# Gated edge convolution, GRU node update and equivariant tensor-product message passing

A Trainium2 kernel in raw Bass, and a series of changes to it. Each change is traced through the code, then its result is given.

The program runs as a chain of blocks: `node_tables` normalises the nodes, builds two lookup tables and prepares edge directions and radial functions, then `gated_edges`, `gru_nodes`, `tensor_edges` and `output_nodes` follow. Node work goes through `over_quads` in quads of 512 nodes, with integer steps at both ends and a `Fori` loop between them; edge work goes in groups of 512 edges through rings of buffers. Source rows are fetched by indirect DMA, and sums over edges are collected in the SBUF tensor `agg`. Every engine has its own program, and explicit semaphores with counted waits order them, including the reuse of buffers such as the two halves of `emb`. In `output_nodes`, the scalar and vector engines copy the two halves of `agg` into `sums`, the tensor engine multiplies them by `w_out`, and the vector engine adds `nodes`.

## The inputs

The reference program's inputs, by name, type and shape:

~~~text
x: float32 [12500, 128]
src: int32 [200000]
dst: int32 [200000]
edge_attr_3: float32 [200000, 3]
edge_attr_64: float32 [200000, 64]
edge_weight: float32 [200000]
L0_gnn_W1: float32 [320, 128]
L0_gnn_b1: float32 [128]
L0_gnn_ln_g: float32 [128]
L0_gnn_ln_b: float32 [128]
L0_gnn_W2: float32 [128, 128]
L0_gnn_b2: float32 [128]
L0_gnn_gate_w: float32 [64, 1]
L0_gnn_gate_b: float32 [1]
L0_gnn_W_ih: float32 [384, 128]
L0_gnn_b_ih: float32 [384]
L0_gnn_W_hh: float32 [384, 128]
L0_gnn_b_hh: float32 [384]
L1_gnn_W_up0: float32 [32, 32]
L1_gnn_W_up1: float32 [32, 32]
L1_gnn_mlp_w0: float32 [8, 64]
L1_gnn_mlp_b0: float32 [64]
L1_gnn_mlp_w1: float32 [64, 64]
L1_gnn_mlp_b1: float32 [64]
L1_gnn_mlp_w2: float32 [64, 128]
L1_gnn_mlp_b2: float32 [128]
L1_gnn_W_out0: float32 [64, 32]
L1_gnn_W_out1: float32 [64, 32]
~~~

## The kernel

This version passes the check below. Parts that the changes do not touch are left out, as marked.

~~~python
import concourse.bass as bass
from concourse import mybir
from contextlib import ExitStack
import math
F32 = mybir.dt.float32
BF16 = mybir.dt.bfloat16
I32 = mybir.dt.int32
ALU = mybir.AluOpType
ACT = mybir.ActivationFunctionType
AX = mybir.AxisListType
P = 128
D = 128
ED = 64
TILES = 4
GROUP = TILES * P
QUAD = 4 * P
SLOTS = 4
UNROLL = 8
BATCH = 4
SUM_LAG = 6
MUL = 32
NB = 8
HID = 64
MSG = 9 * MUL
EPS = 1e-5
SQ3 = 3.0 ** 0.5
SPLITS = 3
def tile_offset(i):
    return (i % 2) * (GROUP // 2) + (i // 2) * P
def reached(step, n):
    return not isinstance(step, int) or step >= n
def layout(N, E):
    NP = -(-(N + 1 + P) // QUAD) * QUAD
    NG = -(-E // GROUP)
    NG = -(-NG // UNROLL) * UNROLL
    windows = N // P + 1
    J = -(-(NG * windows + UNROLL) // P)
    return NP, NG, J
def program(nc, io, N, E):
    NP, NG, J = layout(N, E)
    dram = {}
    def scratch(name, shape, dt):
        dram[name] = nc.dram_tensor(name, shape, dt).ap()
# ... lines 44 to 56 left out
    with ExitStack() as ctx:
        def sb(name, shape, dt):
            return ctx.enter_context(nc.sbuf_tensor(name, shape, dt))
        keep = {
# ... lines 61 to 65 left out
            "meta_in": [ctx.enter_context(nc.semaphore(f"meta_in{u}")) for u in range(UNROLL)],
            "edge_in": [ctx.enter_context(nc.semaphore(f"edge_in{u}")) for u in range(UNROLL)],
            "gathered": [ctx.enter_context(nc.semaphore(f"gathered{u}")) for u in range(UNROLL)],
            "base_in": [ctx.enter_context(nc.semaphore(f"base_in{b}")) for b in range(UNROLL // BATCH)],
            "started": ctx.enter_context(nc.semaphore("started")),
# ... lines 71 to 77 left out
def node_tables(nc, io, dram, keep, NP, NG, J):
    agg, nodes, iota, ident, eps, ctl = (keep[k] for k in ("agg", "nodes", "iota", "ident", "eps", "ctl"))
    PG = NG // BATCH
    C = NG * GROUP // P
    NQ = NP // QUAD
    LAG, PEEL = 6, 12
    with ExitStack() as ctx:
        def sb(name, shape, dt):
            return ctx.enter_context(nc.sbuf_tensor("tables_" + name, shape, dt))
        def pb(name):
            return ctx.enter_context(nc.psum_tensor("tables_" + name, [P, 4, D], F32))
        def sem(name):
            return ctx.enter_context(nc.semaphore("tables_" + name))
# ... lines 91 to 135 left out
        stored = [sem(f"stored{s}") for s in range(SLOTS)]
        joining = sem("joining")
        measured, moments, scaled, normed_s, turned, hT_ready = (sem(n) for n in (
            "measured", "moments", "scaled", "normed", "turned", "hT_ready"))
        kept, multiplied, a_ready = sem("kept"), sem("multiplied"), sem("a_ready")
        part0, rest0, part1, part2 = (sem(n) for n in ("part0", "rest0", "part1", "part2"))
        dst_in, edges_in = sem("dst_in"), sem("edges_in")
        spans_out, spans_in, steps_out, steps_in = (sem(n) for n in ("spans_out", "spans_in", "steps_out", "steps_in"))
        spans, listing, listed, items, iotas = (sem(n) for n in ("spans", "listing", "listed", "items", "iotas"))
        numbered = sem("numbered")
        squared, summed, rooted, inverted, unit = (sem(n) for n in ("squared", "summed", "rooted", "inverted", "unit"))
        clipped, shifted, bell = sem("clipped"), sem("shifted"), sem("bell")
        items_out, y_out = sem("items_out"), sem("y_out")
        emb_out = [sem("emb_out0"), sem("emb_out1")]
        block = ctx.enter_context(nc.Block())
        def after(q, n):
            return isinstance(q, int) and q == n
        @block.sync
        def _(sp):
            sp.dma_start(dst_rows, io["dst_flat"].rearrange("a (p q e) -> (a p) q e", p=PG, q=BATCH)).then_inc(dst_in, 16)
            sp.dma_start(wab[:], io["w1_nodes"]).then_inc(w_in, 16)
            sp.dma_start(b1[:, 0, :], io["b1"].broadcast_to([P, D])).then_inc(w_in, 16)
            sp.dma_start(gate_b[:], io["gate_b"].broadcast_to([P, 1])).then_inc(w_in, 16)
            sp.dma_start(ident[:], io["ident"]).then_inc(w_in, 16)
            def step(q, s):
                if has_quad(q, NQ):
                    if reached(q, SLOTS):
                        sp.wait_ge(normed_s, q - SLOTS + 1)
                    sp.dma_start(x[:, s], quad_rows(io["x"], q)).then_inc(x_in[s], 16)
                if has_quad(q - LAG, NQ):
                    r, z = q - LAG, (s - LAG) % SLOTS
                    sp.wait_ge(a_ready, r + 1)
                    sp.dma_start(quad_rows(dram["a_table"], r), a_out[:, z]).then_inc(stored[z], 16)
                    sp.wait_ge(part2, r + 1)
                    sp.dma_start(quad_rows(dram["b_table"], r), b_out[:, z].rearrange("p t k d -> p t (k d)")).then_inc(stored[z], 16)
                if after(q, 3):
                    sp.wait_ge(spans, 1)
                    sp.dma_start(dram["group_lo"].rearrange("a (p q) -> (a p) q", p=PG), lo4[:]).then_inc(spans_out, 16)
                    sp.dma_start(dram["group_extra"].rearrange("a (p q) -> (a p) q", p=PG), extra4[:]).then_inc(spans_out, 16)
                    sp.wait_ge(spans_out, 32)
                    sp.dma_start(lo_row[:], dram["group_lo"]).then_inc(spans_in, 16)
                    sp.dma_start(extra_row[:], dram["group_extra"]).then_inc(spans_in, 16)
                    sp.dma_start(lo0[:], dram["group_lo"][:, 0:1].broadcast_to([P, 1])).then_inc(spans_in, 16)
                if after(q, 6):
                    sp.wait_ge(listed, 1)
                    sp.dma_start(dram["group_end"], end_row[:]).then_inc(steps_out, 16)
                    sp.dma_start(dram["group_step"], step_row[:]).then_inc(steps_out, 16)
                if after(q, 8):
                    sp.wait_ge(iotas, 1)
                    sp.wait_ge(steps_out, 32)
                    several = sp.value_load(ctl[0:1, 1:2], min_val=0, max_val=1)
                    with sp.If(several == 0):
                        sp.dma_start(dram["item_group"][:, 0:NG], group_row[:]).then_inc(items_out, 16)
                        sp.dma_start(dram["item_base"][:, 0:NG], lo_row[:]).then_inc(items_out, 16)
                        sp.dma_start(dram["sum_base"][:, SUM_LAG:SUM_LAG + NG], lo_row[:]).then_inc(items_out, 16)
                        sp.dma_start(dram["item_base_f"][:, 0:NG], work_row[:]).then_inc(items_out, 16)
                    sp.dma_start(dram["sum_base"][:, 0:SUM_LAG], first[:]).then_inc(items_out, 16)
# ... lines 193 to 205 left out
            for out in emb_out:
                sp.wait_ge(out, 16 * NB // 2)
            for s in range(SLOTS):
                if NQ > s:
                    sp.wait_ge(stored[s], 32 * ((NQ - s - 1) // SLOTS + 1))
        @block.vector
        def _(dve):
# ... lines 213 to 224 left out
            then(nc.vector.tensor_tensor(span4[:], hi4[:], lo4[:], ALU.subtract))
            nc.vector.tensor_scalar(extra4[:], span4[:], P.bit_length() - 1, None, ALU.arith_shift_right).then_inc(spans, 1)
            dve.wait_ge(w_in, 64)
            nc.vector.tensor_reduce(means[:, 0:2], wab[:], AX.X, ALU.add)
            nc.vector.tensor_reduce(means[:, 2:3], b1[:], AX.X, ALU.add).then_inc(chain, 1)
            dve.wait_ge(chain, 1)
            nc.vector.tensor_scalar(means[:], means[:], 1.0 / D, None, ALU.mult).then_inc(chain, 1)
            dve.wait_ge(chain, 2)
            for k in range(2):
# ... lines 234 to 240 left out
            def step(q, s):
# ... lines 242 to 269 left out
                if has_quad(q - 1, NQ):
                    r, z, v = q - 1, (s - 1) % SLOTS, (s - 1) % 2
                    dve.wait_ge(scaled, 2 * r + 2)
                    if reached(r, 2):
                        dve.wait_ge(turned, r - 1)
                    for t in range(4):
                        last = nc.vector.tensor_scalar(normed[:, v, t, :], x[:, z, t, :], mv[:, v, t, 0:1], rstd[:, v, t:t + 1],
                                                       ALU.subtract, ALU.mult)
                    last.then_inc(normed_s, 1)
                if after(q, 1):
                    dve.wait_ge(edges_in, 32)
                    nc.vector.tensor_scalar(far, dist, 1.0, 4.0, ALU.is_gt, ALU.mult).then_inc(clipped, 1)
                    dve.wait_ge(clipped, 1)
                    nc.vector.tensor_scalar(dist, dist, 0.0, 1.0, ALU.max, ALU.min).then_inc(clipped, 1)
                    dve.wait_ge(clipped, 2)
                    nc.vector.tensor_tensor(dist, dist, far, ALU.add).then_inc(clipped, 1)
                if after(q, 2):
                    dve.wait_ge(spans_in, 48)
                    then(nc.vector.tensor_scalar(work_row[:], extra_row[:], 1.0, None, ALU.add))
# ... lines 289 to 296 left out
                    nc.vector.tensor_scalar(ctl[0:1, 0:1], total[0:1, 0:1], UNROLL.bit_length() - 1, None, ALU.arith_shift_right)
                    then(nc.vector.tensor_scalar(ctl[0:1, 1:2], end_row[0:1, NG - 1:NG], float(NG), None, ALU.is_gt))
                    nc.vector.memset(ctl[0:1, 2:4], 0).then_inc(listed, 1)
                if after(q, 6):
                    dve.wait_ge(rooted, 1)
                    nc.vector.tensor_scalar(norm, norm, 1e-12, 1.0 / SQ3, ALU.add, ALU.mult).then_inc(inverted, 1)
                    dve.wait_ge(inverted, 1)
                    nc.vector.reciprocal(norm, norm).then_inc(inverted, 1)
            over_quads(dve, step, NQ, LAG, PEEL)
            several = dve.value_load(ctl[0:1, 1:2], min_val=0, max_val=1)
            with dve.If(several == 1):
                dve.wait_ge(steps_in, 32)
                dve.wait_ge(numbered, 1)
                nc.vector.memset(group_of, 0.0)
                nc.vector.tensor_scalar(base_of, slot, float(P), lo0[:, 0:1], ALU.mult, ALU.add).then_inc(listing, 1)
                dve.wait_ge(listing, done[0] + 1)
                with dve.Fori(0, NG) as g:
                    nc.vector.tensor_scalar(passed, slot, end_all[:, bass.ds(g, 1)], step_all[:, bass.ds(g, 1)],
                                            ALU.is_ge, ALU.mult)
# ... lines 316 to 321 left out
                nc.vector.tensor_scalar(live, slot, end_all[:, NG - 1:NG], None, ALU.is_lt)
                nc.vector.tensor_scalar(base_of, base_of, -float(NP - P), None, ALU.add).then_inc(listing, 1)
                dve.wait_ge(listing, summed_all + 1)
                nc.vector.tensor_tensor(group_int, group_of, live, ALU.mult)
                nc.vector.tensor_tensor(base_of, base_of, live, ALU.mult).then_inc(listing, 1)
                dve.wait_ge(listing, summed_all + 2)
                nc.vector.tensor_scalar(base_int, base_of, float(NP - P), None, ALU.add)
                nc.vector.tensor_scalar(base_f, base_of, float(NP - P), None, ALU.add).then_inc(listing, 1)
                dve.wait_ge(listing, summed_all + 3)
                dve.sem_inc(items, 1)
        @block.scalar
        def _(act):
            nc.scalar.preload_act_table_set("natural_log_exp_and_others")
            act.wait_ge(spans, 1)
            def step(q, s):
# ... lines 337 to 346 left out
                if has_quad(q, NQ):
                    v = s % 2
                    act.wait_ge(moments, q + 1)
                    nc.scalar.activation(rstd[:, v], mv[:, v, :, 1], ACT.Ln, bias=keep["eps"][:]).then_inc(scaled, 1)
                    act.wait_ge(scaled, 2 * q + 1)
                    nc.scalar.activation(rstd[:, v], rstd[:, v], ACT.Exp, scale=-0.5).then_inc(scaled, 1)
                if has_quad(q - 1, NQ):
                    r, v = q - 1, (s - 1) % 2
# ... lines 355 to 358 left out
                    act.wait_ge(hT_ready, r + 1)
                    nc.scalar.copy(nodes[:, bass.ds(r * QUAD, QUAD)], hT[:, v]).then_inc(kept, 1)
                if after(q, 0):
                    act.dma_start(dist, io["edge_dist"]).then_inc(edges_in, 16)
                    act.dma_start(vec, io["edge_vec"]).then_inc(edges_in, 16)
                if after(q, 2):
                    act.wait_ge(edges_in, 32)
                    for k, square in enumerate((emb[:, 0, :], emb[:, 1, :], norm)):
                        last = nc.scalar.activation(square, vec[:, :, k], ACT.Square)
                    last.then_inc(squared, 1)
                if after(q, 4):
                    act.wait_ge(summed, 2)
                    nc.scalar.activation(norm, norm, ACT.Sqrt).then_inc(rooted, 1)
                    nc.scalar.preload_act_table_set("natural_log_exp_and_others")
                    act.wait_ge(clipped, 3)
                    act.wait_ge(iotas, 1)
                for b in range(NB):
                    if after(q, max(4, 3 + b)):
                        if b >= 2:
                            act.wait_ge(emb_out[b % 2], 16 * (b // 2))
                        nc.scalar.activation(emb[:, b % 2, :], dist, ACT.Square, bias=centers[:, b:b + 1],
                                             scale=float(NB - 1)).then_inc(shifted, 1)
                        act.wait_ge(shifted, b + 1)
                        nc.scalar.activation(emb[:, b % 2, :], emb[:, b % 2, :], ACT.Exp, bias=log_height[:], scale=-0.5).then_inc(bell, 1)
                        act.wait_ge(bell, b + 1)
                        act.dma_start(dram["emb_edges"][b:b + 1, :].rearrange("a (p c) -> (a p) c", p=P),
                                      emb[:, b % 2, :]).then_inc(emb_out[b % 2], 16)
            over_quads(act, step, NQ, LAG, PEEL)
        @block.gpsimd
        def _(pool):
            nc.gpsimd.iota(group_row[:], [[1, NG]], base=0, channel_multiplier=0)
            nc.gpsimd.iota(centers[:], [[-1, NB]], base=0, channel_multiplier=0, allow_small_or_imprecise_dtypes=True)
            nc.gpsimd.iota(iota[:], [[1, P]], base=0, channel_multiplier=0,
                           allow_small_or_imprecise_dtypes=True).then_inc(iotas, 1)
            nc.gpsimd.memset(agg[:, 0, :], 0.0).then_inc(zeroed, 1)
            def step(q, s):
                if has_quad(q - 5, NQ):
                    r, z = q - 5, (s - 5) % SLOTS
                    pool.wait_ge(part1, r + 1)
                    nc.gpsimd.tensor_tensor(b_out[:, z, :, 2, :], rest[:, z], b_out[:, z, :, 1, :], ALU.subtract).then_inc(part2, 1)
                if after(q, 2):
                    pool.wait_ge(squared, 1)
                    nc.gpsimd.tensor_tensor(norm, norm, emb[:, 0, :], ALU.add).then_inc(summed, 1)
                    pool.wait_ge(summed, 1)
                    nc.gpsimd.tensor_tensor(norm, norm, emb[:, 1, :], ALU.add).then_inc(summed, 1)
                if after(q, 7):
                    pool.wait_ge(inverted, 2)
                    nc.gpsimd.tensor_tensor(vec, vec, norm.unsqueeze(2).broadcast_to([P, C, 3]), ALU.mult).then_inc(unit, 1)
                    pool.wait_ge(unit, 1)
                    pool.dma_start(dram["y_edges"], vec.rearrange("p c k -> p (c k)")).then_inc(y_out, 16)
                if after(q, PEEL - 1):
                    pool.wait_ge(y_out, 16)
                    for out in emb_out:
                        pool.wait_ge(out, 16 * NB // 2)
                    nc.gpsimd.memset(agg[:, 1, :], 0.0).then_inc(zeroed, 1)
            over_quads(pool, step, NQ, LAG, PEEL)
            pool.wait_ge(normed_s, NQ)
            nc.gpsimd.iota(slot, [[1, J]], base=0, channel_multiplier=J, allow_small_or_imprecise_dtypes=True).then_inc(numbered, 1)
            pool.wait_ge(numbered, 1)
            pool.wait_ge(zeroed, 2)
        @block.tensor
        def _(pe):
            def step(q, s):
                if has_quad(q - 2, NQ):
                    r, v = q - 2, s % 2
                    pe.wait_ge(hT_ready, r + 1)
                    if reached(r, 2):
                        pe.wait_ge(a_ready, r - 1)
                        pe.wait_ge(rest0, r - 1)
                    for k, out in enumerate((a_ps[v], b_ps[v])):
                        for t in range(4):
                            last = nc.tensor.matmul(out[:, t, :], hT[:, v, t * P:(t + 1) * P], wab[:, k, :], start=True, stop=True)
                    last.then_inc(multiplied, 1)
                if has_quad(q - 1, NQ):
                    r, v = q - 1, (s - 1) % 2
                    pe.wait_ge(normed_s, r + 1)
                    if reached(r, 2):
                        pe.wait_ge(hT_ready, r - 1)
                    for t in range(4):
                        last = nc.tensor.transpose(hT_ps[v][:, t, :], normed[:, v, t, :], ident[:])
                    last.then_inc(turned, 1)
            pe.wait_ge(centred, 1)
            over_quads(pe, step, NQ, LAG, PEEL)
# ... lines 442 to 453 left out
def over_quads(eng, step, NQ, lag, peel):
    first, end = peel // SLOTS, NQ // SLOTS
    for q in range(min(peel, NQ + lag)):
        step(q, q % SLOTS)
    if end > first:
        with eng.Fori(first, end) as k:
            for s in range(SLOTS):
                step(k * SLOTS + s, s)
    for q in range(max(peel, end * SLOTS), NQ + lag):
        step(q, q % SLOTS)
def quad_use(q, s):
    return q // SLOTS + 1 if isinstance(q, int) else (q - s) // SLOTS + 1
def has_quad(q, NQ):
    return not isinstance(q, int) or 0 <= q < NQ
# ... lines 468 to 471 left out
def gated_edges(nc, io, dram, keep, NP, NG, J):
    agg, iota, ident, ctl = keep["agg"], keep["iota"], keep["ident"], keep["ctl"]
    PRE = D + 1
    MIN_PASSES, MAX_PASSES = NG // UNROLL, P * J // UNROLL
    with ExitStack() as ctx:
        def sb(name, shape, dt):
            return ctx.enter_context(nc.sbuf_tensor("gated_" + name, shape, dt))
        def pb(name, shape):
            return ctx.enter_context(nc.psum_tensor("gated_" + name, shape, F32))
        def sem(name):
            return ctx.enter_context(nc.semaphore("gated_" + name))
# ... lines 483 to 512 left out
        def _(sp):
            passes = sp.value_load(ctl[0:1, 0:1], min_val=MIN_PASSES - 1, max_val=MAX_PASSES - 1) + 1
            loaded = {}
            def step(w, u, drained):
                if u == 0:
                    loaded["group"] = load_pass(nc, mybir.EngineType.SP, dram["item_group"], w, UNROLL, NG - 1)
                    loaded["base"] = load_pass(nc, mybir.EngineType.SP, dram["item_base"], w, UNROLL, NP - P)
                g, first = loaded["group"][u], loaded["base"][u]
                if u % BATCH == 0:
                    if reached(w, UNROLL):
                        sp.wait_ge(by_edge_built, w - UNROLL + BATCH)
                    sp.dma_start(base[:, u:u + BATCH],
                                 dram["item_base_f"][0:1, bass.ds(w, BATCH)].broadcast_to([P, BATCH])).then_inc(base_in[u // BATCH], 16)
                if reached(w, UNROLL):
                    sp.wait_ge(pre_summed, w - UNROLL + 1)
                sp.dma_start(meta[:, u], io["meta"][bass.ds(g, 1)].rearrange("a p k -> (a p) k")).then_inc(meta_in[u], 16)
                sp.dma_start(feat[:, u], io["edge_feat"][bass.ds(g, 1)].rearrange("a p k -> (a p) k")).then_inc(edge_in[u], 16)
                if reached(w, BATCH):
                    sp.wait_ge(pre_mm, w - BATCH + 1)
                sp.dma_start(b_win[:, u % BATCH], dram["b_table"][bass.ds(first, P), :]).then_inc(edge_in[u], 16)
            over_items(sp, step, passes, 0)
        @block.gpsimd
        def _(pool):
            passes = pool.value_load(ctl[0:1, 0:1], min_val=MIN_PASSES - 1, max_val=MAX_PASSES - 1) + 1
            def step(w, u, drained):
                pool.wait_ge(meta_in[u], 16 * use(w, u))
                if reached(w, UNROLL):
                    pool.wait_ge(pre_summed, w - UNROLL + 1)
                pool.sem_inc(started, 1)
                for i in range(TILES):
                    nc.gpsimd.indirect_dma_start(
                        gath[:, u, i, :], None, dram["a_table"],
                        bass.IndirectOffsetOnAxis(ap=meta[:, u, i:i + 1], axis=0)).then_inc(gathered[u], 16)
            over_items(pool, step, passes, 0)
        @block.tensor
# ... lines 548 to 590 left out
        def _(dve):
            passes = dve.value_load(ctl[0:1, 0:1], min_val=MIN_PASSES - 1, max_val=MAX_PASSES - 1) + 1
            dve.wait_ge(w_in, 48)
            nc.vector.tensor_reduce(w_mean[:], w_edge[:, :, 0:D], AX.X, ALU.add).then_inc(chain, 1)
            dve.wait_ge(chain, 1)
            nc.vector.tensor_scalar(w_mean[:], w_mean[:], 1.0 / D, None, ALU.mult).then_inc(chain, 1)
            dve.wait_ge(chain, 2)
            for half in range(2):
# ... lines 599 to 690 left out
def gru_nodes(nc, io, dram, keep, NP):
    agg, ident, nodes = keep["agg"], keep["ident"], keep["nodes"]
    NQ = NP // QUAD
    UP = 1.0 / float(MUL) ** 0.5
    GRU_LAG, GRU_PEEL, UP_LAG, UP_PEEL = 4, 8, 2, 4
    with ExitStack() as ctx:
        def sb(name, shape, dt):
            return ctx.enter_context(nc.sbuf_tensor("gru_" + name, shape, dt))
        def pb(name):
            return ctx.enter_context(nc.psum_tensor("gru_" + name, [P, QUAD], F32))
        def sem(name):
            return ctx.enter_context(nc.semaphore("gru_" + name))
# ... lines 703 to 741 left out
        def _(sp):
            for tile, name in ((w2, "w2"), (b2, "b2"), (w_ih, "w_ih"), (w_hh, "w_hh")):
                sp.dma_start(tile[:], io[name]).then_inc(w_in, 16)
            def gru_step(q, s):
                if has_quad(q, NQ):
                    if reached(q, SLOTS):
                        sp.wait_ge(x1_ready, q - SLOTS + 1)
                    sp.dma_start(x[:, s], quad_rows(io["x"], q)).then_inc(x_in[s], 16)
            def up_step(q, s):
                if has_quad(q - 2, NQ):
                    r, z = q - 2, (s - 2) % SLOTS
                    sp.wait_ge(u_ready, r + 1)
                    sp.dma_start(quad_rows(dram["u_table"], r), up[:, z]).then_inc(u_stored[z], 16)
            over_quads(sp, gru_step, NQ, 0, GRU_PEEL)
            over_quads(sp, up_step, NQ, UP_LAG, UP_PEEL)
            for s in range(SLOTS):
                if NQ > s:
                    sp.wait_ge(u_stored[s], 16 * ((NQ - s - 1) // SLOTS + 1))
# ... lines 760 to 846 left out
        def _(pool):
            def gru_step(q, s):
                if has_quad(q - 2, NQ):
                    r, v = q - 2, s % 2
                    pool.wait_ge(diff, r + 1)
                    nc.gpsimd.tensor_tensor(oT[:, v], oT[:, v], zT[:, v], ALU.mult).then_inc(mixed, 1)
                    pool.wait_ge(mixed, 2 * r + 1)
                    nc.gpsimd.tensor_tensor(oT[:, v], oT[:, v], nT[:, v], ALU.add).then_inc(mixed, 1)
            over_quads(pool, gru_step, NQ, GRU_LAG, GRU_PEEL)
            pool.wait_ge(m_copied, NQ)
            nc.gpsimd.memset(agg[:], 0.0).then_inc(cleared, 1)
            pool.wait_ge(cleared, 1)
        @block.vector
        def _(dve):
            dve.wait_ge(w_in, 16 * 7)
            nc.vector.tensor_tensor(b_sum[:], b_ih[:], b_hh[:], ALU.add).then_inc(biases, 1)
            def gru_step(q, s):
# ... lines 864 to 898 left out
                if has_quad(q - 4, NQ):
                    r, v = q - 4, s % 2
                    dve.wait_ge(moments, r + 1)
                    nc.vector.tensor_copy(mv_all[:, bass.ds(4 * r, 4), :], mv[:, v]).then_inc(noted, 1)
                if has_quad(q - 1, NQ):
                    r, v = q - 1, (s - 1) % 2
# ... lines 905 to 908 left out
                    nc.vector.scalar_tensor_tensor(out=nT[:, v], in0=n_ps[:], scalar=b_hh[:, 2:3], in1=rT[:],
                                                   op0=ALU.add, op1=ALU.mult).then_inc(n_in, 1)
                    dve.wait_ge(n_in, 2 * r + 1)
                    nc.vector.tensor_tensor(nT[:, v], nT[:, v], i_ps[:], ALU.add).then_inc(n_in, 1)
# ... lines 913 to 928 left out
def tensor_edges(nc, io, dram, keep, NP, NG, J):
    agg, iota, ctl = keep["agg"], keep["iota"], keep["ctl"]
    MIN_PASSES, MAX_PASSES = NG // UNROLL, P * J // UNROLL
    HALF = GROUP // 2
    KIN = 2 * NB
    VEC = slice(MUL, 4 * MUL)
    with ExitStack() as ctx:
        def sb(name, shape, dt):
            return ctx.enter_context(nc.sbuf_tensor("tensor_" + name, shape, dt))
        def pb(name, shape):
            return ctx.enter_context(nc.psum_tensor("tensor_" + name, shape, F32))
        def sem(name):
            return ctx.enter_context(nc.semaphore("tensor_" + name))
# ... lines 942 to 973 left out
        def _(sp):
            passes = sp.value_load(ctl[0:1, 0:1], min_val=MIN_PASSES - 1, max_val=MAX_PASSES - 1) + 1
            loaded = {}
            def step(w, u, drained):
                if u == 0:
                    loaded["group"] = load_pass(nc, mybir.EngineType.SP, dram["item_group"], w, UNROLL, NG - 1)
                g = loaded["group"][u]
                if u % BATCH == 0:
                    if reached(w, UNROLL):
                        sp.wait_ge(built, w - UNROLL + BATCH)
                    sp.dma_start(base[:, u:u + BATCH],
                                 dram["item_base_f"][0:1, bass.ds(w, BATCH)].broadcast_to([P, BATCH])).then_inc(base_in[u // BATCH], 16)
                if reached(w, UNROLL):
                    sp.wait_ge(msg_ready, w - UNROLL + 1)
                sp.dma_start(meta[:, u], io["meta"][bass.ds(g, 1)].rearrange("a p k -> (a p) k")).then_inc(meta_in[u], 16)
                if isinstance(w, int) and w == 0:
                    sp.wait_ge(cleared, 1)
                sp.dma_start(y[:, u].rearrange("p i k -> p (i k)"),
                             dram["y_edges"][:, bass.ds(g * (TILES * 3), TILES * 3)]).then_inc(edge_in[u], 16)
                for half in range(2):
                    sp.dma_start(emb[half * NB:(half + 1) * NB, u],
                                 dram["emb_edges"][:, bass.ds(g * GROUP + half * HALF, HALF)]).then_inc(edge_in[u], 16)
            over_items(sp, step, passes, 0)
        @block.gpsimd
        def _(pool):
            passes = pool.value_load(ctl[0:1, 0:1], min_val=MIN_PASSES - 1, max_val=MAX_PASSES - 1) + 1
            meta_before = pool.snap(16 * passes)
            def step(w, u, drained):
                pool.wait_ge(meta_in[u], 16 * use(w, u) + meta_before)
                if reached(w, UNROLL):
                    pool.wait_ge(msg_ready, w - UNROLL + 1)
                pool.sem_inc(started, 1)
                for i in range(TILES):
                    nc.gpsimd.indirect_dma_start(
                        gath[:, u, i, :], None, dram["u_table"],
                        bass.IndirectOffsetOnAxis(ap=meta[:, u, i:i + 1], axis=0)).then_inc(gathered[u], 16)
            over_items(pool, step, passes, 0)
        @block.tensor
        def _(pe):
            passes = pe.value_load(ctl[0:1, 0:1], min_val=MIN_PASSES - 1, max_val=MAX_PASSES - 1) + 1
            edges_before = pe.snap(32 * passes)
            pe.wait_ge(ready, 1)
            pe.wait_ge(w_in, 16 * 6)
            def step(w, u, drained):
                if stage(w, drained, 2):
# ... lines 1019 to 1028 left out
                if stage(w, drained, 0):
                    pe.wait_ge(edge_in[u], 48 * use(w, u) + edges_before)
                    if reached(w, 1):
                        pe.wait_ge(h0_ready, w)
                    nc.tensor.matmul(h0_ps[:, 0:HALF], mlp0[:], emb[:, u], start=True, stop=True).then_inc(h0_mm, 1)
                if stage(w, drained, 1):
                    r, v = w - 1, (u + 1) % 2
                    pe.wait_ge(h0_ready, r + 1)
                    if reached(r, 1):
                        pe.wait_ge(h1_ready, r)
                    nc.tensor.matmul(h1_ps[:, 0:HALF], mlp1[:], h0[:, v], start=True, stop=True).then_inc(h1_mm, 1)
                if stage(w, drained, 4):
                    r, v, a = w - 4, u % 2, u % 4
# ... lines 1042 to 1052 left out
        def _(act):
            for tile, name in ((mlp0, "mlp0"), (mlp1, "mlp1"), (mlp2, "mlp2"), (bias0, "mlp_b0"), (bias1, "mlp_b1"), (bias2, "mlp_b2")):
                act.dma_start(tile[:], io[name]).then_inc(w_in, 16)
            passes = act.value_load(ctl[0:1, 0:1], min_val=MIN_PASSES - 1, max_val=MAX_PASSES - 1) + 1
            act.wait_ge(w_in, 16 * 6)
            def step(w, u, drained):
                if stage(w, drained, 0):
                    v = u % 2
                    act.wait_ge(h0_mm, w + 1)
                    if reached(w, 2):
                        act.wait_ge(h1_mm, w - 1)
                    nc.scalar.activation(h0[:, v], h0_ps[:, 0:HALF], ACT.Silu, bias=bias0[:]).then_inc(h0_ready, 1)
                if stage(w, drained, 1):
                    r, v = w - 1, (u + 1) % 2
                    act.wait_ge(h1_mm, r + 1)
                    if reached(r, 2):
                        act.wait_ge(w_mm, r - 1)
                    nc.scalar.activation(h1[:, v], h1_ps[:, 0:HALF], ACT.Silu, bias=bias1[:]).then_inc(h1_ready, 1)
            over_items(act, step, passes, 1)
        @block.vector
        def _(dve):
# ... lines 1074 to 1076 left out
            gathers_before = dve.snap(16 * TILES * passes)
            nc.vector.memset(emb[:], 0.0).then_inc(cleared, 1)
            nc.vector.memset(ones[:], 1.0)
            dve.wait_ge(w_in, 16 * 6)
            nc.vector.tensor_copy(bias2_part[:, 0, :], bias2[:]).then_inc(split, 1)
            dve.wait_ge(split, 1)
# ... lines 1083 to 1090 left out
            def step(w, u, drained):
# ... lines 1092 to 1101 left out
                if stage(w, drained, 3):
# ... lines 1103 to 1117 left out
                    nc.vector.tensor_tensor(prod[:], vec, y[:, z].unsqueeze(3).broadcast_to([P, TILES, 3, MUL]),
                                            ALU.mult).then_inc(prods, 1)
                    dve.wait_ge(w_mm, r + 1)
                    nc.vector.tensor_tensor(m[:, :, 0:2 * MUL].rearrange("p i (j k) -> p i j k", j=2),
                                            wt[:, :, 0:2 * MUL].rearrange("p i (j k) -> p i j k", j=2),
                                            g[:, :, 0:MUL].unsqueeze(2).broadcast_to([P, TILES, 2, MUL]), ALU.mult).then_inc(scal, 1)
                    dve.wait_ge(prods, r + 1)
                    if reached(r, 1):
                        dve.wait_ge(msg_ready, r)
                    nc.vector.tensor_reduce(dot[:], prod[:].rearrange("p i c k -> p i k c"), AX.X, ALU.add).then_inc(dots, 1)
                    by_component = m[:, :, 3 * MUL:9 * MUL].rearrange("p i (c j k) -> p i j c k", c=3, j=2)
                    nc.vector.tensor_tensor(by_component[:, :, 0], vec,
                                            wt[:, :, 3 * MUL:4 * MUL].unsqueeze(2).broadcast_to([P, TILES, 3, MUL]), ALU.mult)
                    dve.wait_ge(scal, r + 1)
                    nc.vector.tensor_tensor(by_component[:, :, 1],
                                            m[:, :, 0:MUL].unsqueeze(2).broadcast_to([P, TILES, 3, MUL]),
                                            y[:, z].unsqueeze(3).broadcast_to([P, TILES, 3, MUL]), ALU.mult)
                    dve.wait_ge(dots, r + 1)
                    nc.vector.scalar_tensor_tensor(out=m[:, :, 2 * MUL:3 * MUL], in0=dot[:], scalar=1.0 / SQ3,
                                                   in1=wt[:, :, 2 * MUL:3 * MUL], op0=ALU.mult, op1=ALU.mult).then_inc(msg_ready, 1)
            over_items(dve, step, passes, SUM_LAG)
def output_nodes(nc, io, dram, keep, NP):
    agg, nodes = keep["agg"], keep["nodes"]
    NQ = NP // QUAD
    LAG, PEEL = 3, 4
    SCALE = 1.0 / (float(2 * MUL) ** 0.5 * 16.0)
    with ExitStack() as ctx:
        def sb(name, shape, dt):
            return ctx.enter_context(nc.sbuf_tensor("final_" + name, shape, dt))
        def sem(name):
            return ctx.enter_context(nc.semaphore("final_" + name))
        w_out = sb("w_out", [P, 2, D // 2], F32)
        sums = sb("sums", [P, SLOTS, 2, QUAD], F32)
        out = sb("out", [P, SLOTS, QUAD], F32)
        out_ps = [ctx.enter_context(nc.psum_tensor(f"final_out_ps{i}", [P, QUAD], F32)) for i in range(SLOTS)]
        w_in = sem("w_in")
        stored = [sem(f"stored{s}") for s in range(SLOTS)]
        copied = [sem("copied0"), sem("copied1")]
        scaled, out_mm, out_ready = sem("scaled"), sem("out_mm"), sem("out_ready")
        block = ctx.enter_context(nc.Block())
        @block.sync
        def _(sp):
            sp.dma_start(w_out[:], io["w_out"]).then_inc(w_in, 16)
            def step(q, s):
                if has_quad(q - 3, NQ):
                    r, z = q - 3, (s - 3) % SLOTS
                    sp.wait_ge(out_ready, r + 1)
                    sp.dma_start(quad_rows(io["out"], r), out[:, z].rearrange("p (t d) -> p t d", d=D)).then_inc(stored[z], 16)
            over_quads(sp, step, NQ, LAG, PEEL)
            for s in range(SLOTS):
                if NQ > s:
                    sp.wait_ge(stored[s], 16 * ((NQ - s - 1) // SLOTS + 1))
        @block.scalar
        def _(act):
            def step(q, s):
                if has_quad(q, NQ):
                    if reached(q, SLOTS):
                        act.wait_ge(out_mm, q - SLOTS + 1)
                    nc.scalar.copy(sums[:, s, 0], agg[:, 0, bass.ds(q * QUAD, QUAD)]).then_inc(copied[0], 1)
            over_quads(act, step, NQ, LAG, PEEL)
        @block.tensor
        def _(pe):
            pe.wait_ge(scaled, 1)
            def step(q, s):
                if has_quad(q - 1, NQ):
                    r, z = q - 1, (s - 1) % SLOTS
                    for c in range(2):
                        pe.wait_ge(copied[c], r + 1)
                    if reached(r, SLOTS):
                        pe.wait_ge(out_ready, r - SLOTS + 1)
                    for t in range(4):
                        for c in range(2):
                            last = nc.tensor.matmul(out_ps[z][:, t * P + c * D // 2:t * P + (c + 1) * D // 2],
                                                    sums[:, z, c, t * P:(t + 1) * P], w_out[:, c, :], start=True, stop=True)
                    last.then_inc(out_mm, 1)
            over_quads(pe, step, NQ, LAG, PEEL)
        @block.vector
        def _(dve):
            dve.wait_ge(w_in, 16)
            nc.vector.tensor_scalar(w_out[:], w_out[:], SCALE, None, ALU.mult).then_inc(scaled, 1)
            def step(q, s):
                if has_quad(q, NQ):
                    if reached(q, SLOTS):
                        dve.wait_ge(out_mm, q - SLOTS + 1)
                    nc.vector.tensor_copy(sums[:, s, 1], agg[:, 1, bass.ds(q * QUAD, QUAD)]).then_inc(copied[1], 1)
                if has_quad(q - 2, NQ):
                    r, z = q - 2, (s - 2) % SLOTS
                    dve.wait_ge(out_mm, r + 1)
                    if reached(r, SLOTS):
                        dve.wait_ge(stored[z], 16 * (quad_use(r, z) - 1))
                    new, sums_out = (y.rearrange("p (t d) -> p t d", t=4) for y in (out[:, z], out_ps[z][:]))
                    old = nodes[:, bass.ds(r * QUAD, QUAD)].rearrange("p (t d) -> p t d", t=4)
                    nc.vector.tensor_tensor(new[:, :, 0:MUL], sums_out[:, :, 0:MUL], old[:, :, 0:MUL], ALU.add)
                    nc.vector.tensor_tensor(new[:, :, MUL:D].rearrange("p t (k c) -> p t c k", c=3),
                                            sums_out[:, :, MUL:D].rearrange("p t (c k) -> p t c k", c=3),
                                            old[:, :, MUL:D].rearrange("p t (k c) -> p t c k", c=3), ALU.add).then_inc(out_ready, 1)
            over_quads(dve, step, NQ, LAG, PEEL)
def kernel(**inputs):
    import numpy as np
    import concourse.bacc as bacc
    from concourse.bass_utils import run_bass_kernel_spmd
    a = {k: np.asarray(v) for k, v in inputs.items()}
    N, E = a["x"].shape[0], a["src"].shape[0]
    NP, NG, J = layout(N, E)
    EP = NG * GROUP
# ... lines 1223 to 1226 left out
    def by_tile(edges):
        v = edges.reshape(NG, 2, 2, P, -1)
        return np.ascontiguousarray(v.transpose(0, 3, 2, 1, 4)).reshape(NG, P, TILES, -1)
# ... lines 1230 to 1239 left out
    b3 = a["L1_gnn_mlp_b2"].reshape(4, MUL)[order].reshape(D)
    for half in range(2):
        w1_edges[half, :, half, 0:D] = w1[2 * D:]
        w1_edges[half, :, half, D] = a["L0_gnn_gate_w"][:, 0]
        mlp0[half * NB:(half + 1) * NB, half] = a["L1_gnn_mlp_w0"]
        mlp1[half, :, half] = a["L1_gnn_mlp_w1"]
        mlp2[half, :, half] = w3
    w_up = np.zeros((D, 4, MUL), f32)
    w_up[0:MUL, 0] = a["L1_gnn_W_up0"]
    w_out = np.zeros((2, 2, 2, MUL, 2, MUL), f32)
    w_out[0, 0, 0, :, 0] = a["L1_gnn_W_out0"][0:MUL]
    w_out[0, 0, 1, :, 0] = a["L1_gnn_W_out0"][MUL:]
    for c in range(3):
        w_up[MUL + c::3, 1 + c] = a["L1_gnn_W_up1"]
        pair, half = divmod(1 + c, 2)
        w_out[pair, half, 0, :, half] = a["L1_gnn_W_out1"][MUL:]
        w_out[pair, half, 1, :, half] = a["L1_gnn_W_out1"][0:MUL]
    arrays = {
        "x": padded(a["x"], NP),
        "meta": np.concatenate([by_tile(src), by_tile(dst)], axis=2)[..., 0],
        "dst_flat": dst.reshape(1, EP),
        "edge_feat": feat.transpose(0, 1, 3, 2).reshape(NG, P, GROUP // 2),
        "edge_vec": vec.transpose(1, 0, 2, 3).reshape(P, NG * TILES, 3),
        "edge_dist": padded(a["edge_weight"], EP).reshape(P, EP // P),
        "ident": np.eye(P, dtype=f32),
        "w1_nodes": w1[:2 * D].reshape(2, D, D).transpose(1, 0, 2),
# ... lines 1266 to 1274 left out
        "b_ih": a["L0_gnn_b_ih"].reshape(3, D).T,
        "b_hh": a["L0_gnn_b_hh"].reshape(3, D).T,
        "w_up": w_up.reshape(D, D),
        "mlp0": mlp0.reshape(P, P),
        "mlp1": mlp1.reshape(P, P),
        "mlp2": mlp2.reshape(P, 2 * D),
        "mlp_b0": np.concatenate([a["L1_gnn_mlp_b0"]] * 2).reshape(P, 1),
        "mlp_b1": np.concatenate([a["L1_gnn_mlp_b1"]] * 2).reshape(P, 1),
        "mlp_b2": np.concatenate([b3, b3]).reshape(1, 2 * D),
        "w_out": w_out.reshape(2, P, D // 2).transpose(1, 0, 2),
    }
    arrays = {k: np.ascontiguousarray(v) for k, v in arrays.items()}
    nc = bacc.Bacc("TRN2", target_bir_lowering=False, num_devices=1)
    io = {k: nc.dram_tensor(f"in_{k}", v.shape, mybir.dt.from_np(v.dtype), kind="ExternalInput").ap() for k, v in arrays.items()}
    io["out"] = nc.dram_tensor("out_nodes", (NP, D), F32, kind="ExternalOutput").ap()
    program(nc, io, N, E)
    result = run_bass_kernel_spmd(nc, [{f"in_{k}": v for k, v in arrays.items()}], core_ids=[0])
    return result.results[0]["out_nodes"][:N]
~~~

## The check

Each version is built for the chip and then run in the instruction-level simulator with its race detector on. The run must end, and the outputs must be finite and agree with the reference within bounds. A version can fail by a data race (a PSUM bank conflict among them), a semaphore race, a deadlock, NaN or inf, wrong values, a read of memory that it has not written, or a refusal by the build. The simulator fills memory that was never written with NaN and refuses most reads of bytes that still belong to an earlier tile.

## Change 1, to the kernel above

~~~diff
--- before.py
+++ after.py
@@ -1177,7 +1177,7 @@
             over_quads(act, step, NQ, LAG, PEEL)
         @block.tensor
         def _(pe):
-            pe.wait_ge(scaled, 1)
+            pe.wait_ge(w_in, 16)
             def step(q, s):
                 if has_quad(q - 1, NQ):
                     r, z = q - 1, (s - 1) % SLOTS
~~~

In `output_nodes`, the tensor engine's opening wait becomes `w_in` at 16 in place of `scaled` at 1. Two things are to be checked: whether every matmul reads `w_out` only after the vector engine's in-place multiply by `SCALE` has landed, and whether the waits on `copied[0]` and `copied[1]` order the tensor engine behind all the vector engine work it relies on.

One DMA loads `w_out` and adds 16 to `w_in`. The vector engine waits for that 16 and then issues its `tensor_scalar`, which multiplies `w_out` by `SCALE` in place. That multiply precedes `over_quads`, so it lies ahead of the `tensor_copy` of quad 0, whose completion raises `copied[1]` to 1. The first matmuls come at step 1 with r = 0, behind `pe.wait_ge(copied[c], r + 1)` for both values of c. The vector engine's queue is strictly first in, first out. The quad 0 copy stands behind the multiply in that queue, and it has finished before any matmul starts, so the scaled weights have landed.

`copied[0]` and `copied[1]` each rise once per quad, in quad order, so r + 1 means that both halves of `sums[:, z]` are filled. From r = 4 on, `out_ps[z]` is rewritten only after `out_ready` reaches r - 3, which the vector engine's second add of quad r - 4 raises. The weights, the sums and the free accumulator are each behind a wait, and `scaled` is now raised without being awaited.

Verdict: it passes the check.

Result: the version passed the check.

## Change 2, to the kernel above

~~~diff
--- before.py
+++ after.py
@@ -373,7 +373,7 @@
                     act.wait_ge(clipped, 3)
                     act.wait_ge(iotas, 1)
                 for b in range(NB):
-                    if after(q, max(4, 3 + b)):
+                    if after(q, 4 + b):
                         if b >= 2:
                             act.wait_ge(emb_out[b % 2], 16 * (b // 2))
                         nc.scalar.activation(emb[:, b % 2, :], dist, ACT.Square, bias=centers[:, b:b + 1],
~~~

In `node_tables`, the scalar engine's pass for radial function `b` now runs at step `4 + b` instead of `max(4, 3 + b)`. Two things are to be checked: whether the pass for `b = 7` is issued without waiting on anything behind Pool's `emb_out` waits at step `PEEL - 1`, and whether each reuse of `emb[:, b % 2, :]` follows the store that reads it.

`PEEL` is 12, and Pool's `after(q, PEEL - 1)` already relies on the integer step 11. The new steps 4 to 11 therefore all exist, and all eight passes are emitted. At step 11 the pass for b = 7 waits for `emb_out[1]` at 48, from the stores of b = 1, 3 and 5, and for `shifted` and `bell` at 8, which its own activations raise. Pool's step 11 first handles r = 6 and raises `part2` to 7, then waits for both `emb_out` at 64. The next count, `part2` at 8, is awaited by the sync engine at its step 13, after its load of quad 11. The stores of b = 6 and b = 7 bring both semaphores to 64, and Pool proceeds.

Each half of `emb` is reused every second pass, behind `act.wait_ge(emb_out[b % 2], 16 * (b // 2))`: 16 for b = 2 and 3, 32 for 4 and 5, 48 for 6 and 7. One store per half is in flight at a time, and the Trainium skill's DMA page says that the full 16 means all data has landed. The first radial use of either half follows `act.wait_ge(summed, 2)` in step 4, after Pool's adds have read both.

Verdict: it passes the check.

Result: the version passed the check.

## Change 3, on top of change 2

~~~diff
--- before.py
+++ after.py
@@ -373,7 +373,7 @@
                     act.wait_ge(clipped, 3)
                     act.wait_ge(iotas, 1)
                 for b in range(NB):
-                    if after(q, 4 + b):
+                    if after(q, 3 + b):
                         if b >= 2:
                             act.wait_ge(emb_out[b % 2], 16 * (b // 2))
                         nc.scalar.activation(emb[:, b % 2, :], dist, ACT.Square, bias=centers[:, b:b + 1],
~~~

The scalar engine's pass for radial function `b` moves from step `4 + b` to step `3 + b`, with the surrounding waits left in place. Two things are to be checked: whether the first `Square` reads `dist` and `centers` only after `clipped` reaches 3 and `iotas` reaches 1, and whether it overwrites `emb[:, 0, :]` only after Pool's add into `norm` has read it.

With b = 0 the condition becomes `after(q, 3)`, so the first `Square` enters the scalar queue in step 3. The lines `act.wait_ge(clipped, 3)` and `act.wait_ge(iotas, 1)` stand under `if after(q, 4):` and enter it one step later. The `Square` reads `dist` and takes `centers[:, b:b + 1]` as its bias. Pool writes `centers` with the second of its three opening iotas, and the third iota's completion raises `iotas`. In the version it starts from, the first pass was at step 4, behind that wait. Now the read of `centers` stands ahead of the wait that would place it behind Pool's write. Pool's own `pool.wait_ge(squared, 1)` puts Pool behind the scalar engine, which is the opposite direction. The read and the iota's write race.

`emb[:, 0, :]` is a second fault in the same instruction. Pool's first add reads it into `norm` after `squared` reaches 1, and `act.wait_ge(summed, 2)` also belongs to step 4. The `Square` at step 3 can overwrite the buffer before that add has read it. Either of the two alone is a race.

Verdict: it fails with a data race.

Result: the version failed with a data race.

~~~text
RaceCondition: Single-core race (core 0)
READ(tables_centers) without proper synchronization with prior op WRITE(tables_centers) which is Pool instruction #7, but this READ is only synchronized with Pool instructions through #4.
Prior Instruction I-1267 :  PL Iota out=[dt.float32@tables_centers_set:[[8, 128], [1, 8]]] pattern=[[-1, 8]] base=0 channel_multiplier=0 
Current Instruction I-939 : ACT Activation out=[dt.float32@agg_set+22208:[[25600, 128], [1, 1568]]] in=[dt.float32@agg_set+19072:[[25600, 128], [1, 1568]], dt.float32@tables_centers_set:[[8, 128], [1, 1]], 7, 0] func=ActivationFunctionType.Square  update:S[tables_shifted]++1
~~~
